# A change to a kernel

A Trainium2 kernel in raw Bass. Each change is traced through the code before it is run; then its result is given, and at the end why.

## The inputs

The reference program's inputs, by name, type and shape:

~~~text
x: float32 [128, 32, 128]
ctx_1024: float32 [128, 257, 128]
mask_BxS2_bk0: bool [128, 257]
mask_Bx1x1xS2_if1: int32 [128, 1, 1, 257]
L0_xattn_g1: float32 [128]
L0_xattn_b1: float32 [128]
L0_xattn_g2: float32 [128]
L0_xattn_b2: float32 [128]
L0_xattn_Wq: float32 [128, 1024]
L0_xattn_Wkv: float32 [128, 2048]
L0_xattn_Wout: float32 [1024, 128]
L0_attn_W_in: float32 [128, 128]
L0_attn_b_in: float32 [128]
L0_attn_W_gate: float32 [128, 128]
L0_attn_b_gate: float32 [128]
L0_attn_forget_lambda: float32 [128]
L0_ffn_w_gate: float32 [384, 128]
L0_ffn_w_up: float32 [384, 128]
L0_ffn_w_down: float32 [128, 384]
L1_xattn_W_q: float32 [128, 128]
L1_xattn_b_q: float32 [128]
L1_xattn_W_k: float32 [128, 128]
L1_xattn_b_k: float32 [128]
L1_xattn_W_v: float32 [128, 128]
L1_xattn_b_v: float32 [128]
L1_xattn_W_o: float32 [128, 128]
L1_xattn_b_o: float32 [128]
L1_attn_W_qkv: float32 [128, 384]
L1_attn_b_qkv: float32 [384]
L1_attn_W_proj: float32 [128, 128]
L1_attn_b_proj: float32 [128]
L1_ffn_gate_w: float32 [16, 128]
L1_ffn_w_gate_up: float32 [16, 128, 128]
L1_ffn_w_down: float32 [16, 64, 128]
L1_ffn_shared_w_gate: float32 [352, 128]
L1_ffn_shared_w_up: float32 [352, 128]
L1_ffn_shared_w_down: float32 [128, 352]
L1_ffn_shared_gate_w: float32 [1, 128]
~~~

## The kernel

This version passes the check below. Parts that the changes do not touch are left out, as marked.

~~~python
from contextlib import ExitStack
import numpy as np
import concourse.bass as bass
from concourse import mybir
F32 = mybir.dt.float32
BF16 = mybir.dt.bfloat16
F32R = mybir.dt.float32r
U8 = mybir.dt.uint8
I32 = mybir.dt.int32
I16 = mybir.dt.int16
ALU = mybir.AluOpType
ACT = mybir.ActivationFunctionType
AX = mybir.AxisListType
ds = bass.ds
P = 128
B, L, D = 128, 32, 128
N_CTX = 257
TOK = B * L
TILES = TOK // P
BPT = P // L
CH = 512
CHUNKS = TOK // CH
H = 16
# ... lines 24 to 26 left out
HG = H // GROUPS
# ... lines 28 to 39 left out
E_N, E_FF = 16, 64
PAIRS = E_N // 2
SH_FF = 352
SH_BLOCKS = [(0, 128), (128, 128), (256, 96)]
# ... lines 44 to 48 left out
def tile_stats(k, t):
    return k.nc.vector.bn_stats(k.stats[:, ds(t, 1), :], k.x[:, ds(t * D, D)])
def ln_stats(k, stack, name, extra=None, sync=None, gpsimd=None):
# ... lines 52 to 59 left out
    with nc.Block() as block:
        @block.vector
        def _(dve):
            if extra is not None:
                nc.vector.bn_stats(stats[:, TILES, :], extra).then_inc(chain, 1)
                dve.wait_ge(chain, 1)
            first = int(extra is not None)
# ... lines 67 to 69 left out
            dve.wait_ge(chain, first + 3)
            nc.vector.tensor_scalar(mean[:], mean_sum[:], 0.5, None, ALU.mult).then_inc(chain, 1)
            nc.vector.scalar_tensor_tensor(mean_diff[:], mean_diff[:], 0.25, mean_diff[:], ALU.mult, ALU.mult).then_inc(chain, 1)
            dve.wait_ge(chain, first + 5)
            nc.vector.scalar_tensor_tensor(var[:], var[:], 1.0 / D, mean_diff[:], ALU.mult, ALU.add).then_inc(chain, 1)
            dve.wait_ge(chain, first + 6)
# ... lines 76 to 87 left out
            if extra is not None:
                nc.vector.tensor_tensor(inner[:], rstd[:], rstd[:], ALU.mult).then_inc(chain, 1)
                dve.wait_ge(chain, first + 11)
                nc.vector.tensor_tensor(var[:], var[:], inner[:], ALU.mult).then_inc(chain, 1)
                dve.wait_ge(chain, first + 12)
                rsqrt(twice, 2, first + 12)
                nc.vector.tensor_tensor(twice[:], twice[:], rstd[:], ALU.mult).then_inc(chain, 1)
                dve.wait_ge(chain, first + 17)
        @block.scalar
        def _(act):
            for n, root in enumerate((rstd,) if extra is None else (rstd, twice)):
# ... lines 99 to 105 left out
def layer_norm_T(k, name, yT):
    nc = k.nc
    with ExitStack() as stack:
# ... lines 109 to 111 left out
        z_ready, turned, copied = k.sem(f"{name}_z_ready"), k.sem(f"{name}_turned"), k.sem(f"{name}_copied")
        with nc.Block() as block:
            @block.vector
            def _(dve):
                with dve.Fori(0, CHUNKS // 4) as g:
# ... lines 117 to 125 left out
            def _(pe):
                pe.sem_inc(turned, 2)
                with pe.Fori(0, CHUNKS // 4) as g:
                    for i in range(4):
                        c, u = g * 4 + i, i % 2
                        pe.wait_ge(z_ready, c + 1)
                        pe.wait_ge(copied, c + 1)
# ... lines 133 to 136 left out
            def _(act):
                act.sem_inc(copied, 2)
                with act.Fori(0, CHUNKS // 4) as g:
                    for i in range(4):
                        c, u = g * 4 + i, i % 2
                        act.wait_ge(turned, c + 3)
                        nc.scalar.activation(yT[:, ds(c * CH, CH)], bank[u][:], ACT.Copy).then_inc(copied, 1)
                act.wait_ge(copied, CHUNKS + 2)
def ln_parts(k, stack, name):
    nc = k.nc
    tile = lambda part: stack.enter_context(nc.sbuf_tensor(f"{name}_{part}", [P, TILES], F32))
    mean, rstd, mean_sum, mean_diff, var, var_eps, inv, error = (tile(part) for part in (
        "mean", "rstd", "mean_sum", "mean_diff", "var", "var_eps", "inv", "error"))
    chain, inv_ready, root_ready = k.sem(f"{name}_chain"), k.sem(f"{name}_inv_ready"), k.sem(f"{name}_root_ready")
    def norm_chain(dve, meanwhile=None):
        stats = k.stats[:, 0:TILES]
# ... lines 153 to 177 left out
def key_order(cols, kt):
    return cols.rearrange("p (j t c) -> p t c j", j=KEY_STEP, t=2)[:, kt]
def setup(k, io):
# ... lines 181 to 183 left out
    k.x = sb("x", [P, TILES * D])
    k.stats = sb("stats", [P, TILES + 1, 6])
# ... lines 186 to 190 left out
    k.head_of_feature = sb("head_of_feature", [P, H])
    k.head_in_group4 = sb("head_in_group4", [P, BPT * HG])
    k.group_of_feature = sb("group_of_feature", [GROUPS, P])
    k.batch_in_tile = sb("batch_in_tile", [P, BPT])
    k.fenwick = sb("fenwick", [P, L])
    k.rank = sb("rank", [P, E_N])
    k.own_value = sb("own_value", [P, D])
    k.ctx_tail = sb("ctx_tail", [B, D])
    k.g1, k.b1, k.g2, k.b2 = (sb(n, [P, D]) for n in ("g1", "b1", "g2", "b2"))
    k.bo, k.bproj = sb("bo", [P, D]), sb("bproj", [P, D])
    k.w_in, k.w_gate = sb("w_inT", [P, P]), sb("w_gateT", [P, P])
    k.wq1, k.wk1, k.wv1, k.wo1 = (sb(n, [P, P]) for n in ("wq1T", "wk1T", "wv1T", "wo1T"))
    k.wqkv, k.wproj = sb("wqkv", [P, 3 * D]), sb("wproj", [P, D])
    k.f_gate, k.f_up, k.f_down = sb("f_gateT", [P, FF0]), sb("f_upT", [P, FF0]), sb("f_downT", [P, FB0, P])
    k.router = sb("router", [P, E_N + 1])
    k.sh_gate, k.sh_up, k.sh_down = sb("sh_gateT", [P, SH_FF]), sb("sh_upT", [P, SH_FF]), sb("sh_downT", [P, 3, D])
    ROWS = 12
    k.cols = sb("cols", [P, ROWS])
    (k.b_in, k.b_gate, k.lam, k.bq1, k.bk1, k.bv1, k.bq2, k.bk2, k.bv2, k.g2c, k.b2c, k.shg) = (
        k.cols[:, j:j + 1] for j in range(ROWS))
    k.xattn0_weights = ExitStack()
    k.A, k.U = (k.xattn0_weights.enter_context(nc.sbuf_tensor(n, [P, H, P], F32)) for n in ("A", "U"))
    with ExitStack() as stack:
        tb = lambda name, shape, dt=F32: stack.enter_context(nc.sbuf_tensor(name, shape, dt))
        rows = tb("rows", [ROWS, D])
        wq0, wkv0, wout0 = tb("wq0", [P, H * DH0]), tb("wkv0", [P, 2 * H * DH0]), tb("wout0", [P, H // 2, D])
        wqT, wkT, wvT = (tb(n, [P, H // 2, P]) for n in ("wq0T", "wk0T", "wv0T"))
        sq = tb("square_weights", [P, 6, P])
        fg, fu, fd = tb("fg", [P, FB0, D]), tb("fu", [P, FB0, D]), tb("fd", [P, FB0, P])
        shg, shu, shd = tb("shg", [P, 3, D]), tb("shu", [P, 3, D]), tb("shd", [P, SH_FF])
        rt = tb("rt", [E_N, D])
        shrow = tb("shrow", [P, P])
        m0, m1 = tb("m0", [B, N_CTX], U8), tb("m1", [B, N_CTX], I32)
        m0b, m1b = tb("m0b", [B, N_CTX], BF16), tb("m1b", [B, N_CTX], BF16)
# ... lines 225 to 269 stand in the diff
        half = lambda t, h: t[DH0 * (h % 2):DH0 * (h % 2 + 1), h // 2, :]
        products = []
        for h in (0, 1, 8, 9):
# ... lines 273 to 279 stand in the diff
        for a, t in ((shg, k.sh_gate), (shu, k.sh_up)):
            for j, (r, m) in enumerate(SH_BLOCKS):
                later_turns.append((t[:, r:r + m].unsqueeze(1), [a[0:m, j, :]]))
        for j, (r, m) in enumerate(SH_BLOCKS):
            later_turns.append((k.sh_down[0:m, j:j + 1, :], [shd[:, r:r + m]]))
        first_product, first_later = len(turns), len(turns) + len(products)
        quant_from = first_later + len(later_turns)
        later_turns.append((k.f_gate[:].rearrange("p (j o) -> p j o", j=FB0), [fg[:, j, :] for j in range(FB0)]))
        later_turns.append((k.f_up[:].rearrange("p (j o) -> p j o", j=FB0), [fu[:, j, :] for j in range(FB0)]))
        later_turns.append((k.f_down[:], [fd[:, j, :] for j in range(FB0)]))
        groups = turns + products + later_turns
        def filled(n):
            dst, srcs = groups[n]
            m = r = P
            if not first_product <= n < first_later:
                m, r = srcs[0].shape[1], srcs[0].shape[0]
            return dst, ps[n % 4][0:m, 0:len(srcs) * r].rearrange("p (n r) -> p n r", r=r)
# ... lines 297 to 316 stand in the diff
                nc.gpsimd.memset(k.minus_rne[:], -RNE)
                nc.gpsimd.memset(k.zero[:], 0.0)
                nc.gpsimd.memset(k.tiny[:], 1e-6).then_inc(consts_ready, 1)
# ... lines 320 to 342 stand in the diff
                    nc.vector.tensor_reduce(qs[:, j, 0, :], blocks(w[:]), AX.X, ALU.max, apply_absolute_value=True)\
                        .then_inc(quant, 1)
                dve.wait_ge(quant, 3)
                nc.vector.tensor_scalar(qs[:, :, 0, :], qs[:, :, 0, :], 1.0 / 7.0, 1e-12, ALU.mult, ALU.max).then_inc(quant, 1)
                dve.wait_ge(quant, 4)
                nc.vector.reciprocal(qs[:, :, 1, :], qs[:, :, 0, :]).then_inc(quant, 1)
                dve.wait_ge(quant, 5)
                flat = lambda a, j: a[:, j, :].rearrange("p (n e) -> p n e", e=WBLK)
                for j, w in enumerate((fg, fu, fd)):
                    nc.vector.tensor_tensor(flat(qt, j), blocks(w[:]), spread(qs[:, j, 1, :]), ALU.mult).then_inc(quant, 1)
                dve.wait_ge(quant, 8)
                nc.vector.tensor_scalar(qt[:], qt[:], RNE, -RNE, ALU.add, ALU.add).then_inc(quant, 1)
# ... lines 355 to 381 stand in the diff
                        pe.wait_ge(copied, n - 3)
                    if first_product <= n < first_later:
                        for j, (lhsT, rhs) in enumerate(srcs):
                            last = nc.tensor.matmul(ps[n % 4][:, j * P:(j + 1) * P], lhsT, rhs, start=True, stop=True)
                    else:
                        m, r = srcs[0].shape[1], srcs[0].shape[0]
                        for j, src in enumerate(srcs):
                            last = nc.tensor.transpose(ps[n % 4][0:m, j * r:(j + 1) * r], src, k.ident[0:r, 0:r])
                    last.then_inc(turned, 1)
def wait(eng, sem, count):
    if not isinstance(count, int) or count > 0:
        eng.wait_ge(sem, count)
def wait_apart(k, eng, sem, count):
    eng.wait_ge(sem, count)
    eng.sem_inc(k.passed, 1)
def run_steps(eng, step, lead, lag=0, rest=8, **place):
    for s in range(-lead, 8):
        step(s // 8, s % 8)
    with eng.bass.Fori(1, (B - rest) // 8, engines=[eng.engine], **place) as g:
        for j in range(8):
            step(g, j)
    for s in range(B - rest, B + lag):
        step(s // 8, s % 8)
def live(g, j, ahead, n=B):
    return not isinstance(g, int) or 0 <= 8 * g + j + ahead < n
def xattn0(k, io):
    nc = k.nc
    with ExitStack() as stack:
        k.latT = stack.enter_context(nc.sbuf_tensor("latT", [P, TOK], F32))
        k.tailT = stack.enter_context(nc.sbuf_tensor("tailT", [P, B], F32))
        sb = lambda name, shape, dt=F32: stack.enter_context(nc.sbuf_tensor(name, shape, dt))
        psum = lambda name: stack.enter_context(nc.psum_tensor(name, [P, CH], F32))
        sem = k.sem
# ... lines 415 to 421 left out
        kept = sb("a_kept", [P, 2, BPT, N_CTX], BF16)
        bias = sb("a_bias", [P, 8, KEYS0])
        qT = sb("a_qT", [P, 2, 2, BPT, H, L], F32R)
# ... lines 425 to 430 left out
        oT = sb("a_oT", [P, H, P])
# ... lines 432 to 438 left out
        stats_ready, mv_ready, var_ready, rstd_ready = sem("a_stats_ready"), sem("a_mv_ready"), sem("a_var_ready"), sem("a_rstd_ready")
# ... lines 440 to 452 left out
        offset = sb("lat_offset", [P, TILES])
        bank, tail_ps = [out_ps[:, u] for u in range(2)], score_ps[0][:, 0:P]
        z2_ready, z2_act, lat_turned, lat_copied, offset_ready = (
            sem(f"lat_{n}") for n in ("z2_ready", "z2_act", "turned", "copied", "offset_ready"))
        lat_scaled, affine_ready, stored = sem("lat_scaled"), sem("lat_affine_ready"), [sem(f"lat_stored{u}") for u in range(2)]
        tail_z, tail_scaled, tail_turned, tail_copied, tail_stored = (
            sem(f"ctx_tail_{n}") for n in ("z", "scaled", "turned", "copied", "stored"))
        wide4 = lambda a: a[:].unsqueeze(1).broadcast_to([P, 4, D])
# ... lines 461 to 469 left out
        def load_raw(sp, g, j):
            sp.dma_start(raw[:, j % 4], io["ctx_1024"][ds(g * 8 + j, 1), 0:2 * P, :].rearrange(
                "b (p t) d -> p (b t) d", t=2)).then_inc(raw_loaded[j % 4], 16)
        def load_kept(sp, t, u):
            sp.dma_start(kept[:, u], k.keep0[ds(t * BPT, BPT), :].unsqueeze(0).broadcast_to([P, BPT, N_CTX])).then_inc(kept_loaded[u], 16)
# ... lines 475 to 478 left out
        def clear(pool):
# ... lines 480 to 482 left out
            for half in (HI, LO):
                nc.gpsimd.tensor_copy(xnT[:, half, :, KEYS0:], k.zero[:].unsqueeze(1).broadcast_to([P, 8, even(KEYS0) - KEYS0]))
            nc.gpsimd.memset(bias[:, :, 2 * P:2 * P + L], 0.0).then_inc(zeroed, 1)
        mean, root, twice = ln_stats(k, stack, "lat_ln", k.ctx_tail[:], first_loads, clear)
        with nc.Block() as block:
            @block.sync
            def _(sp):
                def spread_prob(g, j):
# ... lines 491 to 493 left out
                    for i in range(4):
                        heads = slice(i * L, (i + 1) * L)
                        sp.dma_start(probT[:, n, i].rearrange("p t q -> p (t q)"),
                                     blocks[heads, n].rearrange("c r t g l -> c r (t g l)")).then_inc(probT_loaded[n], 16)
                def step(g, j):
# ... lines 499 to 507 left out
                    if b == 3 and live(g, j, 8):
                        rows = slice(4 * u, 4 * u + 4)
                        batches = ds((t + 2) * BPT, BPT)
                        latents = k.lat_dram[ds((t + 2) * P, P), :].rearrange("(b l) d -> l b d", l=L)
                        for first in (0, P // 2):
                            for r in range(2):
                                sp.dma_start(tail[first + r:first + P // 2:KEY_STEP, rows, :], latents[r * (L // 2):(r + 1) * (L // 2)])\
# ... lines 515 to 530 left out
            def _(pool):
                spread = lambda a: a[:].unsqueeze(1).broadcast_to([P, 2, D])
                def step(g, j):
                    s, t, u, b = g * 8 + j, tile_of(g, j), j // 4, j % 4
                    if live(g, j, 6):
                        n, par = (j + 6) % 8, j % 2
                        pool.wait_ge(z_ready, s + 7)
                        nc.gpsimd.tensor_tensor(xn[:, n], z[:, par], spread(k.g1), ALU.mult).then_inc(scaled, 1)
                        pool.wait_ge(scaled, s + 7)
                        nc.gpsimd.tensor_tensor(xn[:, n], xn[:, n], spread(k.b1), ALU.add).then_inc(xn_ready, 1)
# ... lines 541 to 565 left out
                nc.gpsimd.tensor_tensor(last_row[:, 0, :], last_row[:, 0, :], k.g1[:], ALU.mult).then_inc(tail_scaled, 1)
                pool.wait_ge(tail_scaled, 1)
                nc.gpsimd.tensor_tensor(last_row[:, 1, :], last_row[:, 0, :], k.b1[:], ALU.add).then_inc(tail_scaled, 1)
                for c in range(CHUNKS):
                    pool.wait_ge(lat_scaled, c + 1)
                    nc.gpsimd.tensor_tensor(lat[:, c % 2], lat[:, c % 2], wide4(k.b2), ALU.add).then_inc(affine_ready, 1)
# ... lines 572 to 576 left out
            def _(dve):
                def mask(g, j, grp):
# ... lines 579 to 599 left out
                def step(g, j):
# ... lines 601 to 606 left out
                    if live(g, j, 7):
# ... lines 608 to 611 left out
                        last.then_inc(stats_ready, 1)
# ... lines 613 to 620 left out
                    if live(g, j, 7):
                        par = (j + 1) % 2
                        wait_apart(k, dve, stats_ready, s + 8)
# ... lines 624 to 643 left out
                    if b == 0 and live(g, j, -1):
                        wait_apart(k, dve, x_added, t)
                        tile_stats(k, t - 1).then_inc(x_stats_ready, 1)
                nc.vector.scalar_tensor_tensor(offset[:], mean[:, 0:TILES], -1.0, twice[:, 0:TILES], ALU.mult, ALU.mult).then_inc(offset_ready, 1)
# ... lines 648 to 650 left out
                for c in range(CHUNKS):
# ... lines 652 to 661 left out
                    nc.vector.tensor_tensor(lat[:, u], z2[:, u], wide4(k.g2), ALU.mult).then_inc(lat_scaled, 1)
# ... lines 663 to 668 left out
                dve.wait_ge(x_stats_ready, TILES)
            @block.scalar
            def _(act):
# ... lines 672 to 676 left out
                def normalise(g, j):
                    act.wait_ge(rinv_ready, g * 8 + j + 3)
                    for grp in range(GROUPS):
                        part = prob[:, j % 2, grp, 0:KEYS0]
# ... lines 681 to 725 left out
            def _(pe):
# ... lines 727 to 746 left out
                def tail_values(g, j):
                    if j % 4 == 0:
                        pe.wait_ge(tail_loaded[j // 4], (g + 1) * 80)
                    for half in range(2):
                        part = slice(half * (P // 2), (half + 1) * (P // 2))
# ... lines 752 to 761 left out
                def step(g, j):
# ... lines 763 to 769 left out
                    if b == 0 and live(g, j, -1):
                        pe.wait_ge(oT_ready, s)
                        wait(pe, xnT_ready, s + 5 if live(g, j, 4) else B)
# ... lines 773 to 806 left out
def rglru0(k, io):
    nc = k.nc
    PAIR = 2 * CH
    with ExitStack() as stack:
        sb = lambda name, shape: stack.enter_context(nc.sbuf_tensor(name, shape, F32))
        psum = lambda name: stack.enter_context(nc.psum_tensor(name, [P, CH], F32))
        sem = k.sem
# ... lines 814 to 826 left out
        z_ready, turned, copied, gates_done, in_read, gates_read = (
            sem(f"r_{n}") for n in ("z_ready", "turned", "copied", "gates_done", "in_read", "gates_read"))
# ... lines 829 to 831 left out
        with nc.Block() as block:
            @block.vector
            def _(dve):
# ... lines 835 to 883 left out
                def copy(c):
                    dve.wait_ge(turned, c + 1)
                    nc.vector.tensor_copy(chunk(yT, c), ln_ps[c % 2][:]).then_inc(copied, 1)
# ... lines 887 to 987 left out
            def _(pool):
                def drive(c):
                    pool.wait_ge(copied, c + 1)
                    pool.wait_ge(rooted, c + 1)
                    nc.gpsimd.tensor_tensor(chunk(beta, c), chunk(beta, c), chunk(yT, c), ALU.mult).then_inc(drive_ready, 1)
                def clear(c):
                    pool.wait_ge(squared, c // 2 + 1)
                    nc.gpsimd.tensor_copy(chunk(alpha, c).rearrange("p (b l) -> p b l", l=L)[:, :, 0:1],
                                          k.zero[:].unsqueeze(1).broadcast_to([P, CH // L, 1])).then_inc(cleared, 1)
# ... lines 997 to 1003 left out
            def _(pe):
                def turn(c):
                    pe.wait_ge(z_ready, c + 1)
                    wait(pe, copied, c - 1)
# ... lines 1008 to 1010 left out
                def gates(c):
                    pe.wait_ge(copied, c + 1)
# ... lines 1013 to 1043 left out
def ffn0(k, io):
    nc = k.nc
    W = 2 * CH
    ITEMS = FB0 * TOK // W
    SLOTS = 3
    SIG = 192.0
    SIG_MAX = SIG + 65535.0 / 65536
    with ExitStack() as stack:
        sb = lambda name, shape, dt=F32: stack.enter_context(nc.sbuf_tensor(f"f_{name}", shape, dt))
        psum = lambda name: stack.enter_context(nc.psum_tensor(f"f_{name}", [P, CH], F32))
        sem = lambda name: k.sem(f"f_{name}")
# ... lines 1055 to 1057 left out
        part = sb("part", [P, SLOTS, W])
        rows = sb("rows", [P, 2, P])
# ... lines 1060 to 1086 left out
        copied = {"up": sem("up_copied"), "gate": sem("gate_copied")}
# ... lines 1088 to 1102 left out
        with nc.Block() as block:
            @block.scalar
            def _(act):
# ... lines 1106 to 1120 left out
                def sigmoid(n):
                    wait(act, gs_ready, n - SLOTS + 1)
                    act.wait_ge(g_scaled, n + 1)
                    nc.scalar.activation(part[:, n % SLOTS, :], low(item(all_gate, n)), ACT.Sigmoid, scale=step_of(UG, 1)).then_inc(sig_ready, 1)
# ... lines 1125 to 1150 left out
                for c in range(CHUNKS):
                    if c + 1 < CHUNKS:
                        upper_half(c + 1)
                    for n, t, ps, w in sides:
                        for j in range(FB0):
                            act.wait_ge(done[n], c * FB0 + j + 1)
                            nc.scalar.activation(chunk(t[:, j], c), ps[j][:], ACT.Copy, scale=step_of(Y)).then_inc(copied[n], 1)
# ... lines 1158 to 1181 left out
            def _(pool):
# ... lines 1183 to 1185 left out
                for c in range(1, CHUNKS):
                    pool.wait_ge(y_hi, c + 1)
                    nc.gpsimd.tensor_tensor(chunk(yT, c), chunk(yT, c), k.minus_rne[:].broadcast_to([P, CH]), ALU.add).then_inc(y_clean, 1)
# ... lines 1189 to 1192 left out
            def _(dve):
# ... lines 1194 to 1224 left out
                def find_scale(i, maxima, factor=None):
# ... lines 1226 to 1228 left out
                    nc.vector.tensor_copy(rows[:, 0:n], q[:, 0].unsqueeze(2).broadcast_to([P, n, P])).then_inc(ready, 1)
# ... lines 1230 to 1247 left out
                def max_side(i, c):
                    n, t, ps, w = sides[i]
                    dve.wait_ge(copied[n], (c + 1) * FB0)
# ... lines 1251 to 1334 left out
            def _(pe):
# ... lines 1336 to 1348 left out
                def products(c):
# ... lines 1350 to 1354 left out
                    for n, t, ps, w in sides:
                        for j in range(FB0):
                            wait(pe, copied[n], (c - 1) * FB0 + j + 1)
# ... lines 1358 to 1381 left out
def xattn1(k, io):
    nc = k.nc
    sem = k.sem
    with ExitStack() as stack:
# ... lines 1386 to 1394 left out
        projected, copied, tail_loaded, tail_turned, tail_ready, v_copied, v_stored, bv_ready, bv_done, bo_ready, k_copied = (
            sem(f"b_pre_{n}") for n in ("projected", "copied", "tail_loaded", "tail_turned", "tail_ready",
# ... lines 1397 to 1422 left out
        kept_loaded, v_rows_loaded = ([sem(f"b_{n}_loaded{u}") for u in range(2)] for n in ("kept", "v_rows"))
# ... lines 1424 to 1438 left out
        with nc.Block() as block:
            @block.sync
            def _(sp):
# ... lines 1442 to 1470 left out
                sp.dma_start(tail[:], io["ctx_1024"][:, N_CTX - 1, :]).then_inc(tail_loaded, 16)
# ... lines 1472 to 1481 left out
            def _(pool):
                def keys(t, u, loads):
                    slots = slice(4 * u, 4 * u + 4)
                    wait_apart(k, pool, kept_loaded[u], loads * 16)
                    nc.gpsimd.tensor_scalar(bias[:, slots, :], kept[:, u], NEG0, -NEG0, ALU.mult, ALU.add)
                    pool.wait_ge(k_copied, 1)
                    nc.gpsimd.tensor_copy(kT[:, slots, N_CTX - 1:N_CTX], k_tail[:, ds(t * BPT, BPT)].unsqueeze(2)).then_inc(keys_ready, 1)
                def queries(t, u):
                    pool.wait_ge(copied, t // 4 + 1 if isinstance(t, int) else CHUNKS)
# ... lines 1491 to 1494 left out
                def step(g, j):
                    s, t, u, b = g * 8 + j, tile_of(g, j), j // 4, j % 4
                    if live(g, j, 1):
                        pool.wait_ge(rinv_ready, s + 2)
                        wait(pool, out_ready, s)
                        nc.gpsimd.tensor_tensor(weight[:, (j + 1) % 2].rearrange("p (g f) -> p g f", g=GROUPS),
                                                k.own_value[:].rearrange("p (g f) -> p g f", g=GROUPS),
                                                rinv[:, (j + 1) % 8, :].unsqueeze(2).broadcast_to([P, GROUPS, L]), ALU.mult).then_inc(weight_ready, 1)
                    if live(g, j, 4):
                        n, rows = (j + 4) % 4, (j + 4) // 4 % 2
                        if n == 0:
                            pool.wait_ge(v_rows_loaded[rows], (g + (j + 4) // 8 + 1) * 16)
                        pool.wait_ge(exped, (s + 5) * 4)
                        nc.gpsimd.tensor_tensor(last_part[:, (j + 4) % 8].rearrange("p (g f) -> p g f", g=GROUPS),
                                                v_rows[:, rows, n].rearrange("p (g f) -> p g f", g=GROUPS),
                                                prob[:, n, :, N_CTX - 1:N_CTX].broadcast_to([P, GROUPS, L]), ALU.mult).then_inc(last_ready, 1)
# ... lines 1511 to 1516 left out
                    if b == 2 and live(g, j, 0):
# ... lines 1518 to 1520 left out
                        nc.gpsimd.tensor_tensor(xt, xt, k.bo[:], ALU.add).then_inc(biased, 1)
# ... lines 1522 to 1525 left out
            def _(dve):
                def mask(g, j, grp):
# ... lines 1528 to 1544 left out
                def step(g, j):
# ... lines 1546 to 1557 left out
                    if b == 0 and live(g, j, -1):
# ... lines 1559 to 1563 left out
                        tile_stats(k, t - 1).then_inc(x_stats_ready, 1)
# ... lines 1565 to 1570 left out
                nc.vector.tensor_copy(bv[:], k.bv1.broadcast_to([P, P])).then_inc(bv_ready, 1)
                for c in range(CHUNKS):
# ... lines 1573 to 1581 left out
                    if c == 6:
# ... lines 1583 to 1585 left out
                        nc.vector.tensor_tensor(k.bo[:], bv_ps, k.bo[:], ALU.add).then_inc(bo_ready, 1)
                run_steps(dve, step, LEAD, LAG, REST)
                dve.wait_ge(x_stats_ready, TILES)
            @block.scalar
            def _(act):
# ... lines 1591 to 1612 left out
                def step(g, j):
# ... lines 1614 to 1616 left out
                    if live(g, j, 7) or live(g, j, 0):
                        first = W0 if live(g, j, 0) else C0
                        end = C0 + 2 * P if live(g, j, 7) else C0
                        act.wait_ge(in_turned, s + 8)
                        nc.scalar.activation(turned_in[:, (j + 7) % 8, first:end], in_ps[:, first:end], ACT.Copy).then_inc(in_copied, 1)
# ... lines 1622 to 1624 left out
                def queries(c):
                    act.wait_ge(projected, c + 1)
                    nc.scalar.activation(q_all[:, c * CH:(c + 1) * CH], q_ps[c % 2][:], ACT.Identity, bias=k.bq1).then_inc(copied, 1)
# ... lines 1628 to 1639 left out
            def _(pe):
                def score(g, j):
# ... lines 1642 to 1649 left out
                    for grp in range(GROUPS):
                        rows = slice(grp * 32, grp * 32 + 32)
                        last = nc.tensor.matmul(score_ps[grp][:, 0:N_CTX], qbd[rows, tile, n], kT[rows, (j + 5) % 8, :], start=True, stop=True)
                    last.then_inc(scored, 1)
                def values(g, j, kt):
                    if kt == 0:
                        pe.wait_ge(probT_loaded[pair_slot(j)], pair_loads(g, j))
                    for grp in range(GROUPS):
                        rows = slice(grp * 32, grp * 32 + 32)
# ... lines 1659 to 1704 left out
                def queries(c):
                    pe.wait_ge(ln_copied, c + 1)
                    wait(pe, copied, c - 1)
# ... lines 1708 to 1728 left out
                pe.wait_ge(copied, CHUNKS)
# ... lines 1730 to 1740 left out
def attn1(k, io):
    nc = k.nc
    sem = k.sem
    POOL_HEADS = 12
    split, loads = moe_weights(k, io)
    with ExitStack() as stack:
# ... lines 1747 to 1771 left out
        with nc.Block() as block:
            @block.sync
            def _(sp):
                for target, source in loads:
                    sp.dma_start(target(w_raw), source).then_inc(w_loaded, 16)
                sp.wait_ge(w_loaded, 16 * len(loads))
            @block.gpsimd
            def _(pool):
                def step(g, u):
# ... lines 1781 to 1790 left out
                    if live_tile(g, u, 4):
                        xt = k.x[:, ds((t + 4) * D, D)]
                        wait(pool, z_ready, t + 5)
                        nc.gpsimd.tensor_tensor(xt, xt, k.bproj[:], ALU.add).then_inc(biased, 1)
# ... lines 1795 to 1800 left out
            def _(dve):
                def step(g, u):
# ... lines 1803 to 1820 left out
                    if live_tile(g, u, 3):
                        dve.wait_ge(v_done, t + 4)
                        nc.vector.tensor_tensor(v[:, (u + 3) % 4], v_ps[:].rearrange("p (b d) -> p b d", d=D),
                                                k.own_value[:].unsqueeze(1).broadcast_to([P, BPT, D]), ALU.mult).then_inc(v_ready, 1)
                    if live_tile(g, u, -2):
                        wait_apart(k, dve, x_added, t - 1)
                        tile_stats(k, t - 2).then_inc(x_stats_ready, 1)
# ... lines 1828 to 1840 left out
                def mask_rows():
                    nc.vector.tensor_copy(query_row[:].rearrange("p (b l) -> p b l", l=L),
                                          k.ident[0:L, 0:L].unsqueeze(1).broadcast_to([L, BPT, L])).then_inc(rows_ready, 1)
                    nc.vector.tensor_copy(mask_row[:], k.fenwick[0:L, :].unsqueeze(1).broadcast_to([L, H, L])).then_inc(rows_ready, 1)
                norm_chain(dve, mask_rows)
                run_tiles(dve, step, LEAD, LAG)
                dve.wait_ge(x_stats_ready, TILES)
            @block.scalar
            def _(act):
                def step(g, u):
# ... lines 1851 to 1881 left out
                    if isinstance(g, int) and (-1 <= t < 4 or TILES - 8 <= t < TILES - 3):
                        n = t + 1 if t < 4 else t - (TILES - 8) + 5
                        act.wait_ge(w_loaded, 16 * len(loads))
# ... lines 1885 to 1888 left out
            def _(pe):
                def step(g, u):
# ... lines 1891 to 1895 left out
                    if live_tile(g, u, 1):
# ... lines 1897 to 1903 left out
                        for b in range(BPT):
                            rows = slice(b * L, (b + 1) * L)
# ... lines 1906 to 1908 left out
                    if live_tile(g, u, -2):
                        pe.wait_ge(oT_ready, t - 1)
                        nc.tensor.matmul(proj_ps[:, D:2 * D], oT[:], k.wproj[:], start=True, stop=True).then_inc(proj_done, 1)
# ... lines 1912 to 1917 left out
                    if live_tile(g, u, 3):
# ... lines 1919 to 1922 left out
                        nc.tensor.matmul(qk_ps[:, P:2 * P], k.wqkv[:, D:2 * D], y[:, n, :, 0, :], start=True, stop=True).then_inc(qk_done, 1)
# ... lines 1924 to 1932 left out
                    if live_tile(g, u, 0):
# ... lines 1934 to 1936 left out
                        for grp in range(GROUPS):
                            for b in range(BPT):
                                rows = slice(b * L, (b + 1) * L)
                                cols = slice(grp * HG * DH1, (grp + 1) * HG * DH1)
# ... lines 1941 to 1947 left out
        last = nc.tensor.matmul(out, w(a), x(b), start=(start and n == 0), stop=(stop and n == len(PASSES) - 1))
    return last
def moe_weights(k, io):
# ... lines 1951 to 1954 left out
    last = SH_BLOCKS[2][1]
# ... lines 1956 to 1965 left out
    loads = [(lambda raw: per_expert(raw, 0), gate_up[:, :, 0:E_FF]), (lambda raw: per_expert(raw, 1), gate_up[:, :, E_FF:2 * E_FF]),
             (lambda raw: raw[:, 2, :].rearrange("p (n d) -> p n d", d=D), io["L1_ffn_w_down"].rearrange("(p e) f d -> (e f) p d", e=2))]
    return split, loads
def moe1(k, io):
    nc = k.nc
    sem = k.sem
    SHARED = len(SH_BLOCKS)
# ... lines 1973 to 1978 left out
    with ExitStack() as stack:
# ... lines 1980 to 1985 left out
        rest, marked, first, second = (sb(f"m_{n}", [P, TILES, E_N]) for n in ("rest", "marked", "first", "second"))
# ... lines 1987 to 1999 left out
        z_act, z_dve, z_turned, copied, y_hi, y_lo, routed, gathered, offset_ready, comb_zeroed = (
            sem(f"m_{n}") for n in ("z_act", "z_dve", "z_turned", "copied", "y_hi", "y_lo", "routed", "gathered", "offset_ready", "comb_zeroed"))
        chain, exped, comb_turned = ([sem(f"m_{n}{part}") for part in range(2)] for n in ("chain", "exped", "comb_turned"))
# ... lines 2003 to 2010 left out
        rows = lambda j: SH_BLOCKS[j][1] if j < SHARED else P
# ... lines 2012 to 2038 left out
        with nc.Block() as block:
            @block.sync
            def _(sp):
                def store_weights(part):
                    tiles = tiles_of(part)
                    sp.wait_ge(comb_turned[part], 1)
                    for i in range(BPT):
                        sp.dma_start(k.comb_dram[i, :, tiles.start * L:tiles.stop * L],
                                     combT[i * L:i * L + COLS, tiles, :].rearrange("e t l -> e (t l)")).then_inc(comb_stored, 16)
# ... lines 2048 to 2079 left out
            def _(pe):
# ... lines 2081 to 2087 left out
                def route(c):
                    pe.wait_ge(copied, c + 1)
# ... lines 2090 to 2142 left out
            def _(act):
# ... lines 2144 to 2158 left out
                def exps(part):
                    tiles = tiles_of(part)
                    act.wait_ge(chain[part], 12)
                    nc.scalar.activation(powers[:, 0, tiles], gap[:, tiles], ACT.Exp)
                    nc.scalar.activation(powers[:, 1, tiles], logits[:, tiles, E_N], ACT.Exp, scale=-1.0).then_inc(exped[part], 1)
# ... lines 2164 to 2174 left out
                for c in range(CHUNKS):
                    act.wait_ge(z_turned, c + 1)
                    wait(act, routed, c - 1)
                    nc.scalar.activation(yT[:, c % 2, :], ln_ps[c % 2][:], ACT.Copy).then_inc(copied, 1)
# ... lines 2179 to 2197 left out
            def _(dve):
# ... lines 2199 to 2205 left out
                def low_half(c):
                    dve.wait_ge(y_hi, c + 1)
                    cols = slice(c * CH, (c + 1) * CH)
# ... lines 2209 to 2214 left out
                def route(part, op):
                    tiles = tiles_of(part)
# ... lines 2217 to 2221 left out
                    if op == 0:
                        dve.wait_ge(gathered, AHEAD if part == 0 else CHUNKS)
                    else:
                        dve.wait_ge(chain[part], op)
# ... lines 2226 to 2239 left out
                    if op == 12:
                        dve.wait_ge(exped[part], 1)
# ... lines 2242 to 2258 left out
                def turn_weights(part):
                    tiles = tiles_of(part)
# ... lines 2261 to 2319 left out
def build(nc, io, out):
# ... lines 2321 to 2325 left out
    def sem(name):
        k.in_use.append(nc.alloc_semaphore(name=name))
        return k.in_use[-1]
    k.sem = sem
# ... lines 2330 to 2345 left out
def constants():
# ... lines 2347 to 2352 left out
    c["c_batch_in_tile"] = (p[:, None] // L == np.arange(BPT)).astype(np.float32)
    fenwick = np.zeros((L, L), bool)
# ... lines 2355 to 2364 left out
    c["c_fenwick"] = np.tile(np.where(fenwick, 0.0, -NEG0), (HG, 1)).astype(np.float32)
    c["c_rank"] = np.tile(E_N - np.arange(E_N), (P, 1)).astype(np.float32)
    return c
def kernel(**inputs):
# ... lines 2369 to 2373 left out
    arrays, io = {}, {}
    for name, a in {**inputs, **constants()}.items():
# ... lines 2376 to 2379 left out
        io[name] = nc.dram_tensor(f"in_{name}", a.shape, _mybir.dt.from_np(a.dtype), kind="ExternalInput").ap()
# ... lines 2381 to 2384 left out
~~~

## The check

Each version is built for the chip and then run in the instruction-level simulator with its race detector on. The run must end, and the outputs must be finite and agree with the reference within bounds. A version can fail by a data race, a semaphore race, a deadlock, NaN or inf, wrong values, a read of memory that it has not written, or a refusal by the build. The simulator fills memory that was never written with NaN and refuses most reads of bytes that still belong to an earlier tile.

## Change 1, to the kernel above

~~~diff
--- before.py
+++ after.py
@@ -225,45 +225,42 @@
         qs = tb("qs", [P, 3, 2, FB0 * D // WBLK])
         qt = tb("qt", [P, 3, FB0 * D])
         ps = [stack.enter_context(nc.psum_tensor(f"setup_ps{j}", [P, CH], F32)) for j in range(4)]
-        first_loaded, loaded, pool_loaded, x_loaded = k.sem("first_weights_loaded"), k.sem("weights_loaded"), k.sem("weights_loaded_pool"), k.sem("x_loaded")
+        wq_loaded, wkv_loaded, wout_loaded, ffn_loaded, mask_loaded, turned_loaded, loaded = (
+            k.sem(f"{n}_loaded") for n in ("wq", "wkv", "wout", "ffn_weights", "mask", "turned_weights", "constants"))
+        XPART = TILES // 4
+        x_loaded = [k.sem(f"x_loaded{part}") for part in range(4)]
         ident_ready, consts_ready = k.sem("ident_ready"), k.sem("consts_ready")
         quant, quant_ready = k.sem("quant_chain"), k.sem("weights_quantised")
         turned, copied = k.sem("weights_turned"), k.sem("weights_copied")
         stats_ready = k.sem("x_stats_ready")
         rows_ready, mask_ready, mask_stored = k.sem("shared_gate_column"), k.sem("mask_ready"), k.sem("mask_stored")
-        first = [(wkv0[:], io["L0_xattn_Wkv"]), (wq0[:], io["L0_xattn_Wq"]),
-                 (wout0[:], io["L0_xattn_Wout"].rearrange("(p r) d -> r p d", r=P))]
-        loads = [
+        row = lambda ap: ap.rearrange("(a d) -> a d", a=1)
+        from_dram = lambda n: row(io[n]).broadcast_to([P, D])
+        act_turned = [(sq[:, j, :], io[n]) for j, n in enumerate(
+            ("L0_attn_W_in", "L0_attn_W_gate", "L1_xattn_W_q", "L1_xattn_W_k", "L1_xattn_W_v", "L1_xattn_W_o"))]
+        act_turned.append((rt[:], io["L1_ffn_gate_w"]))
+        sync_turned = [(shd[:], io["L1_ffn_shared_w_down"])]
+        for a, n in ((shg, "L1_ffn_shared_w_gate"), (shu, "L1_ffn_shared_w_up")):
+            sync_turned.append((a[:, 0:2, :], io[n][0:2 * P, :].rearrange("(j p) d -> p j d", p=P)))
+            sync_turned.append((a[0:SH_BLOCKS[2][1], 2, :], io[n][2 * P:2 * P + SH_BLOCKS[2][1], :]))
+        for j, n in enumerate(("L0_attn_b_in", "L0_attn_b_gate", "L0_attn_forget_lambda", "L1_xattn_b_q", "L1_xattn_b_k", "L1_xattn_b_v")):
+            sync_turned.append((rows[j:j + 1, :], row(io[n])))
+        sync_turned.append((rows[6:9, :], io["L1_attn_b_qkv"].rearrange("(a d) -> a d", a=3)))
+        sync_turned.append((rows[9:10, :], row(io["L0_xattn_g2"])))
+        sync_turned.append((rows[10:11, :], row(io["L0_xattn_b2"])))
+        sync_turned.append((rows[11:12, :], io["L1_ffn_shared_gate_w"]))
+        masks = [(m0[:], io["mask_BxS2_bk0"].bitcast(U8).rearrange("(b s) -> b s", b=B)), (m1[:], io["mask_Bx1x1xS2_if1"].rearrange("b o u s -> b (o u s)"))]
+        by_pool = [(k.ctx_tail[:], io["ctx_1024"][:, N_CTX - 1, :]), (k.g1[:], from_dram("L0_xattn_g1")), (k.b1[:], from_dram("L0_xattn_b1")),
+                   (k.batch_in_tile[:], io["c_batch_in_tile"]), (k.rank[:], io["c_rank"])]
+        by_sync = [
+            (k.g2[:], from_dram("L0_xattn_g2")), (k.b2[:], from_dram("L0_xattn_b2")),
+            (k.wqkv[:], io["L1_attn_W_qkv"]), (k.wproj[:], io["L1_attn_W_proj"]),
             (k.head_of_feature[:], io["c_head_of_feature"]), (k.head_in_group4[:], io["c_head_in_group4"]),
-            (k.group_of_feature[:], io["c_group_of_feature"]),
-            (k.batch_in_tile[:], io["c_batch_in_tile"]), (k.fenwick[:], io["c_fenwick"]),
-            (k.rank[:], io["c_rank"]),
+            (k.group_of_feature[:], io["c_group_of_feature"]), (k.fenwick[:], io["c_fenwick"]),
             (k.own_value[:], io["c_own_value"]),
-            (k.ctx_tail[:], io["ctx_1024"][:, N_CTX - 1, :]),
-            (k.wqkv[:], io["L1_attn_W_qkv"]), (k.wproj[:], io["L1_attn_W_proj"]),
-            (fg[:], io["L0_ffn_w_gate"].rearrange("(j p) d -> p j d", p=P)),
-            (fu[:], io["L0_ffn_w_up"].rearrange("(j p) d -> p j d", p=P)),
-            (fd[:].rearrange("p j d -> p (j d)"), io["L0_ffn_w_down"]),
-            (shd[:], io["L1_ffn_shared_w_down"]), (rt[:], io["L1_ffn_gate_w"]),
-            (m0[:], io["mask_BxS2_bk0"].bitcast(U8).rearrange("(b s) -> b s", b=B)), (m1[:], io["mask_Bx1x1xS2_if1"].rearrange("b o u s -> b (o u s)")),
+            (k.bo[:], from_dram("L1_xattn_b_o")), (k.bproj[:], from_dram("L1_attn_b_proj")),
         ]
-        for j, n in enumerate(("L0_attn_W_in", "L0_attn_W_gate", "L1_xattn_W_q", "L1_xattn_W_k", "L1_xattn_W_v", "L1_xattn_W_o")):
-            loads.append((sq[:, j, :], io[n]))
-        for a, n in ((shg, "L1_ffn_shared_w_gate"), (shu, "L1_ffn_shared_w_up")):
-            for j, (r, m) in enumerate(SH_BLOCKS):
-                loads.append((a[0:m, j, :], io[n][r:r + m, :]))
-        row = lambda ap: ap.rearrange("(a d) -> a d", a=1)
-        for n, a in (("L0_xattn_g1", k.g1), ("L0_xattn_b1", k.b1), ("L0_xattn_g2", k.g2), ("L0_xattn_b2", k.b2),
-                     ("L1_xattn_b_o", k.bo), ("L1_attn_b_proj", k.bproj)):
-            loads.append((a[:], row(io[n]).broadcast_to([P, D])))
-        for j, n in enumerate(("L0_attn_b_in", "L0_attn_b_gate", "L0_attn_forget_lambda", "L1_xattn_b_q", "L1_xattn_b_k", "L1_xattn_b_v")):
-            first.append((rows[j:j + 1, :], row(io[n])))
-        first.append((rows[6:9, :], io["L1_attn_b_qkv"].rearrange("(a d) -> a d", a=3)))
-        first.append((rows[9:10, :], row(io["L0_xattn_g2"])))
-        first.append((rows[10:11, :], row(io["L0_xattn_b2"])))
-        first.append((rows[11:12, :], io["L1_ffn_shared_gate_w"]))
-        by_sync, by_pool = loads[0::4] + loads[1::4] + loads[2::4], loads[3::4]
-        turns = [(k.cols[:].unsqueeze(1), [rows[:]])]
+        turns = []
         for w, base, t in ((wq0, 0, wqT), (wkv0, 0, wkT), (wkv0, H * DH0, wvT)):
             for h in range(0, H // 2, 4):
                 turns.append((t[:, h:h + 4, :], [w[:, base + (h + j) * P:base + (h + j + 1) * P] for j in range(4)]))
@@ -273,7 +270,7 @@
             heads = range(h, h + 8, 2)
             products.append((k.A[:, h:h + 7:2, :], [(half(wqT, i), half(wkT, i)) for i in heads]))
             products.append((k.U[:, h:h + 7:2, :], [(half(wvT, i), half(wout0, i)) for i in heads]))
-        later_turns = []
+        later_turns = [(k.cols[:].unsqueeze(1), [rows[:]])]
         for j, a in enumerate((k.w_in, k.w_gate, k.wq1, k.wk1, k.wv1, k.wo1)):
             later_turns.append((a[:].unsqueeze(1), [sq[:, j, :]]))
         later_turns.append((k.router[:, 0:E_N].unsqueeze(1), [rt[:]]))
@@ -297,20 +294,29 @@
         with nc.Block() as block:
             @block.sync
             def _(sp):
-                sp.dma_start(k.x[:].rearrange("p (t d) -> p t d", d=D),
-                             io["x"].rearrange("(t b) l d -> (b l) t d", b=BPT)).then_inc(x_loaded, 16)
-                for dst, src in first[1::2]:
-                    sp.dma_start(dst, src).then_inc(first_loaded, 16)
+                def load_x(part):
+                    tiles = slice(part * XPART, (part + 1) * XPART)
+                    sp.dma_start(k.x[:].rearrange("p (t d) -> p t d", d=D)[:, tiles, :],
+                                 io["x"].rearrange("(t b) l d -> (b l) t d", b=BPT)[:, tiles, :]).then_inc(x_loaded[part], 16)
+                sp.dma_start(wq0[:], io["L0_xattn_Wq"]).then_inc(wq_loaded, 16)
+                load_x(0)
+                load_x(1)
+                for w, n in ((fg, "L0_ffn_w_gate"), (fu, "L0_ffn_w_up")):
+                    sp.dma_start(w[:], io[n].rearrange("(j p) d -> p j d", p=P)).then_inc(ffn_loaded, 16)
+                sp.dma_start(fd[:].rearrange("p j d -> p (j d)"), io["L0_ffn_w_down"]).then_inc(ffn_loaded, 16)
+                for dst, src in sync_turned:
+                    sp.dma_start(dst, src).then_inc(turned_loaded, 16)
+                load_x(2)
+                load_x(3)
                 for dst, src in by_sync:
                     sp.dma_start(dst, src).then_inc(loaded, 16)
                 sp.wait_ge(mask_ready, 2)
                 sp.dma_start(k.keep0, m0b[:]).then_inc(mask_stored, 16)
                 sp.dma_start(k.keep1, m1b[:]).then_inc(mask_stored, 16)
+                sp.wait_ge(loaded, 16 * (len(by_sync) + len(by_pool)))
                 sp.wait_ge(mask_stored, 32)
             @block.gpsimd
             def _(pool):
-                for dst, src in by_pool:
-                    pool.dma_start(dst, src).then_inc(pool_loaded, 16)
                 nc.gpsimd.memset(k.ident[:], 0.0).then_inc(ident_ready, 1)
                 nc.gpsimd.memset(k.minus_half[:], -0.5)
                 nc.gpsimd.memset(k.rne[:], RNE)
@@ -320,23 +326,28 @@
                 pool.wait_ge(ident_ready, 1)
                 nc.gpsimd.affine_select(out=k.ident[:], in_=k.ident[:], compare_op=ALU.not_equal, fill=1.0, base=0,
                                         pattern=[[-1, P]], channel_multiplier=1).then_inc(ident_ready, 1)
+                for dst, src in masks:
+                    pool.dma_start(dst, src).then_inc(mask_loaded, 16)
+                for dst, src in by_pool:
+                    pool.dma_start(dst, src).then_inc(loaded, 16)
                 pool.wait_ge(ident_ready, 2)
                 pool.wait_ge(consts_ready, 1)
             @block.vector
             def _(dve):
-                dve.wait_ge(x_loaded, 16)
-                with dve.Fori(0, TILES // 4) as g:
-                    for j in range(4):
-                        last = tile_stats(k, g * 4 + j)
+                def stats_of(part):
+                    dve.wait_ge(x_loaded[part], 16)
+                    for t in range(part * XPART, (part + 1) * XPART):
+                        last = tile_stats(k, t)
                     last.then_inc(stats_ready, 1)
-                dve.wait_ge(stats_ready, TILES // 4)
-                dve.wait_ge(loaded, 16 * len(by_sync))
-                dve.wait_ge(pool_loaded, 16 * len(by_pool))
+                stats_of(0)
+                stats_of(1)
+                dve.wait_ge(mask_loaded, 16 * len(masks))
                 nc.vector.tensor_copy(m0b[:, 0:2 * P].rearrange("b (r c) -> b c r", c=L), m0[:, 0:2 * P].rearrange("b (c r) -> b c r", c=L))
                 nc.vector.tensor_copy(m0b[:, 2 * P:N_CTX], m0[:, 2 * P:N_CTX]).then_inc(mask_ready, 1)
                 nc.vector.tensor_scalar(m1b[:, 0:2 * P].rearrange("b (r c) -> b c r", c=L), m1[:, 0:2 * P].rearrange("b (c r) -> b c r", c=L),
                                         0.0, None, ALU.not_equal)
                 nc.vector.tensor_scalar(m1b[:, 2 * P:N_CTX], m1[:, 2 * P:N_CTX], 0.0, None, ALU.not_equal).then_inc(mask_ready, 1)
+                dve.wait_ge(ffn_loaded, 48)
                 blocks = lambda a: a.rearrange("p j (n e) -> p (j n) e", e=WBLK)
                 spread = lambda a: a.unsqueeze(2).broadcast_to([P, FB0 * D // WBLK, WBLK])
                 for j, w in enumerate((fg, fu, fd)):
@@ -355,27 +366,34 @@
                 dve.wait_ge(quant, 9)
                 for j, w in enumerate((fg, fu, fd)):
                     nc.vector.tensor_tensor(blocks(w[:]), flat(qt, j), spread(qs[:, j, 0, :]), ALU.mult).then_inc(quant_ready, 1)
-                dve.wait_ge(copied, 1)
+                stats_of(2)
+                stats_of(3)
+                dve.wait_ge(copied, first_later + 1)
                 nc.vector.tensor_copy(k.router[:, E_N:E_N + 1], k.shg).then_inc(rows_ready, 1)
                 dve.wait_ge(rows_ready, 1)
+                dve.wait_ge(stats_ready, 4)
             @block.scalar
             def _(act):
-                for dst, src in first[0::2]:
-                    act.dma_start(dst, src).then_inc(first_loaded, 16)
+                act.dma_start(wkv0[:], io["L0_xattn_Wkv"]).then_inc(wkv_loaded, 16)
+                act.dma_start(wout0[:], io["L0_xattn_Wout"].rearrange("(p r) d -> r p d", r=P)).then_inc(wout_loaded, 16)
+                for dst, src in act_turned:
+                    act.dma_start(dst, src).then_inc(turned_loaded, 16)
                 for n in range(len(groups)):
                     act.wait_ge(turned, n + 1)
                     nc.scalar.activation(*filled(n), ACT.Copy).then_inc(copied, 1)
                 act.wait_ge(copied, len(groups))
             @block.tensor
             def _(pe):
-                pe.wait_ge(first_loaded, 16 * len(first))
                 pe.wait_ge(ident_ready, 2)
+                pe.wait_ge(wq_loaded, 16)
                 for n, (dst, srcs) in enumerate(groups):
+                    if n == H // 8:
+                        pe.wait_ge(wkv_loaded, 16)
                     if n == first_product:
+                        pe.wait_ge(wout_loaded, 16)
                         pe.wait_ge(copied, first_product)
                     if n == first_later:
-                        pe.wait_ge(loaded, 16 * len(by_sync))
-                        pe.wait_ge(pool_loaded, 16 * len(by_pool))
+                        pe.wait_ge(turned_loaded, 16 * (len(act_turned) + len(sync_turned)))
                     if n == quant_from:
                         pe.wait_ge(quant_ready, 3)
                     if n >= 4:
~~~

### Trace

1. Hunks in diff order.
 - Semaphores and lists: `first_loaded`, `loaded`, `pool_loaded` and `x_loaded` become seven load semaphores plus `x_loaded[0..3]`. Load lists become `act_turned`, `sync_turned`, `masks`, `by_pool` and `by_sync`. `turns` loses the cols entry.
 - `later_turns` now begins with the cols entry.
 - sync: `wq0`, x parts 0 and 1, ffn weights, `sync_turned`, x parts 2 and 3, `by_sync`; a new wait on `loaded`.
 - gpsimd: its DMAs move after the `affine_select`; the masks come first.
 - vector: the `Fori` over tiles becomes `stats_of(part)`; waits are narrowed; `copied` wait becomes `first_later + 1`.
 - scalar: loads `wkv0`, `wout0`, `act_turned`.
 - tensor: staged waits on `wq_loaded`, `wkv_loaded`, `wout_loaded`, `turned_loaded`.

2. Is every buffer of the old lists still loaded? Old `first`: `wkv0` and `wout0` are on act, `wq0` on sync. Rows 0 to 5, 6:9, 9, 10 and 11 are in `sync_turned`, twelve rows in all. Old `loads`: head_of_feature, head_in_group4, group_of_feature, fenwick, own_value, wqkv, wproj, g2, b2, bo and bproj are in `by_sync` (11). ctx_tail, g1, b1, batch_in_tile and rank are in `by_pool` (5). fg, fu and fd go on `ffn_loaded`; sq and rt are in `act_turned` (6 + 1 = 7); m0 and m1 are in `masks`. Nothing is missing.

3. Are the merged shared-expert loads the same bytes? `a[:, 0:2, :]` takes rows 0:256 as `(j p) d -> p j d`, so j = 0 holds rows 0 to 127 and j = 1 rows 128 to 255. `a[0:96, 2, :]` takes rows 256 to 351. That equals `SH_BLOCKS` (0,128), (128,128), (256,96). The later turn reads `a[0:m, j, :]`, with m = 96 for j = 2, so partitions 96 to 127 of block 2 are not read. `sync_turned` counts 1 + 4 + 6 + 1 + 1 + 1 + 1 = 15.

4. Group numbering. `turns` has H // 2 = 8 head pairs in steps of 4 for each of wqT, wkT and wvT: groups 0,1 read `wq0`; 2,3 and 4,5 read `wkv0`. `first_product` = 6. Products: h in (0, 1, 8, 9), two each, make 8, so `first_later` = 14. Cols is group 14, and `quant_from` is computed after the turned entries are appended, so it counts cols.

5. Does PE read a weight before it lands? n = 0: `pe.wait_ge(wq_loaded, 16)` is met only by the `wq0` DMA. n = 2: `if n == H // 8` gives 2, the first reader of `wkv0`. n = 6: `wout_loaded` 16 and `copied` 6 precede the first product, which reads `wqT`, `wkT`, later `wvT` and `wout0`; copies 0 to 5 wrote exactly those transposes. n = 14: `turned_loaded` is awaited at 16 * 22 = 352, the sum of 7 act and 15 sync increments of 16. The quant groups wait for `quant_ready` 3, which follows the DVE rewrite of fg, fu, fd. Each read has a closing wait.

6. PSUM reuse: `ps[n % 4]` is rewritten under `copied >= n - 3`. At n = 4 that is 1, the copy of group 0; at n = 14 it is 11, the copy of group 10, which used bank 14 % 4 = 2. Moving cols keeps the rule. `filled(14)`: m = 128, r = 12, destination [128, 1, 12], PSUM slice 12 columns; shapes agree. For 6 to 13 the test `first_product <= n < first_later` stays true.

7. Is `k.shg` read too early? It is column 11 of `k.cols`, written by the scalar copy of group 14. That copy raises `copied` to 15. `dve.wait_ge(copied, first_later + 1)` is 15. The old value 1 would have been wrong after the move, and it was changed with it. `k.router[:, E_N]` is disjoint from the `0:E_N` columns written by ACT.

8. The statistics. XPART = 32 / 4 = 8. Part 0 covers tiles 0 to 7, columns 0 to 1023; part 3 covers 24 to 31. Each part's DMA has its own semaphore with a single increment of 16, so no other DMA can fill the count. `stats_of` waits, then runs 8 `tile_stats`, and the last raises `stats_ready`. Four parts give 4, matching `dve.wait_ge(stats_ready, 4)`. All four x DMAs are awaited. DMA of part 1 writes other columns than those part 0 reads.

9. Masks and quantisation on DVE. `mask_loaded` is awaited at 32 = both mask DMAs before m0 and m1 are read. Then `ffn_loaded` 48 = three DMAs of 16 before the `tensor_reduce` over fg, fu, fd. Both are full totals; the Trainium skill says only the full sum of a shared DMA semaphore shows that all data landed, and no wait here takes a partial sum.

10. Who orders the constants for later phases? The DVE waits on `loaded` and `pool_loaded` are gone. SP has `sp.wait_ge(loaded, 16 * (len(by_sync) + len(by_pool)))` = 16 * 16 = 256 before its block ends. No instruction printed inside this block reads those buffers. Later phases start after the block. Thus ctx_tail, g1 and the rest are ordered by that wait.

11. `loaded` is now raised from both the sync queue and the gpsimd queue, which the old code kept on two semaphores. Is the sum still 256? The skill's DMA page has either path add the whole 16 per DMA, one by 16 engines, the other by the k engines plus the sequencer's remainder. So the arithmetic holds. The same page advises dedicating a semaphore, zero at the first DMA use, but states no refusal of the mix. Whether the builder objects cannot be seen in the code; this remains the residual risk.

12. Deadlock. SP issues every load before its first wait, `mask_ready` 2. DVE reaches the masks after x parts 0 and 1 and the pool's mask DMAs, which wait only for pool's own memset. The chain after is ffn loads, quantisation, `quant_ready`, x parts 2 and 3, then `copied` 15. PE needs `quant_ready` only after group 14 and the other turned groups; ACT needs `turned` alone. DVE raises `quant_ready` before waiting on `copied`, so there is no cycle.

13. Operand rules and names. GpSimd DMAs copy U8 to U8 and I32 to I32, with no transpose. `row` is defined before `from_dram`, and `from_dram` before its calls. `ident_ready` 2 still gates PE. Seven semaphores are added net in `setup`; how `k.in_use` is recycled is left out. SBUF allocation in the printed hunks does not grow.

14. Weighing: no printed access is unordered, no count is off. The riskiest new access is the DVE read of `k.shg` after cols moved to group 14, closed by `dve.wait_ge(copied, first_later + 1)`. The mixed use of `loaded` is the remaining doubt, where a refusal or a semaphore complaint would show. The forecast is a pass.

Verdict before the run: it passes the check (chance of passing: 77 in 100).

### Result

The version failed with a semaphore race.

~~~text
SemaphoreRace: SP (I-75) increments semaphore 106:constants_loaded from 80 to 96 and is not ordered after Pool (I-391)'s wait for it >= 80, which can be met by Pool (I-105) (incremented it to 16), Pool (I-106) (incremented it to 32), Pool (I-107) (incremented it to 48), Pool (I-108) (incremented it to 64), Pool (I-109) (incremented it to 80) and also by Pool (I-106) (incremented it to 32), Pool (I-107) (incremented it to 48), Pool (I-108) (incremented it to 64), Pool (I-109) (incremented it to 80) and this update: on hardware the wait may pass after either.
~~~

## Trying a fix

The message concerns `constants_loaded`, the variable `loaded`. Pool's own increments are I-105 to I-109, the five `by_pool` DMAs: 5 * 16 = 80. SP's I-75 is one of the 11 `by_sync` DMAs, taking 80 to 96. Nothing orders it after Pool's wait I-391 for 80, or after the increments that wait counts, so an SP update can stand in for one of Pool's. The change set this off by putting `loaded` in Pool's `then_inc`; step 11 checked only SP's total of 256. No printed Pool line makes the wait; it is likely a generated or left-out one for Pool's own DMAs. A repair needs a semaphore that only Pool's constant DMAs raise, with SP waiting for both totals. `mask_loaded` is Pool-only already; `turned_loaded` has no Pool DMA, and its only printed wait takes the full 352.

~~~diff
--- before.py
+++ after.py
@@ -230,4 +230,5 @@
         XPART = TILES // 4
         x_loaded = [k.sem(f"x_loaded{part}") for part in range(4)]
+        pool_loaded = k.sem("constants_loaded_pool")
         ident_ready, consts_ready = k.sem("ident_ready"), k.sem("consts_ready")
         quant, quant_ready = k.sem("quant_chain"), k.sem("weights_quantised")
@@ -314,5 +315,6 @@
                 sp.dma_start(k.keep0, m0b[:]).then_inc(mask_stored, 16)
                 sp.dma_start(k.keep1, m1b[:]).then_inc(mask_stored, 16)
-                sp.wait_ge(loaded, 16 * (len(by_sync) + len(by_pool)))
+                sp.wait_ge(loaded, 16 * len(by_sync))
+                sp.wait_ge(pool_loaded, 16 * len(by_pool))
                 sp.wait_ge(mask_stored, 32)
             @block.gpsimd
@@ -330,5 +332,5 @@
                     pool.dma_start(dst, src).then_inc(mask_loaded, 16)
                 for dst, src in by_pool:
-                    pool.dma_start(dst, src).then_inc(loaded, 16)
+                    pool.dma_start(dst, src).then_inc(pool_loaded, 16)
                 pool.wait_ge(ident_ready, 2)
                 pool.wait_ge(consts_ready, 1)
~~~

Pool's wait for 80 then falls on a semaphore whose only increments are the five it counts, and SP's 176 on `loaded` is the full sum of 11 DMAs. Both waits stand before the SP block ends, so later phases keep their ordering. One semaphore is added, and a limit on them or its reuse through `k.in_use` is not visible. A later fault may have been hidden, but the other new waits take full totals, so a pass is likely. Chance of passing: 87 in 100.

The patched version passed the check.

The run confirms the split of `loaded`; the patched version was not run on a chip. It cures the fault and adds no surplus order: SP still waits for all 16 DMAs. Given up are one semaphore and the merged count. The source of Pool's wait stays a guess. "The other new waits take full totals" is false for `copied`, awaited at 15.

## Why change 1 failed

A wait for at least a count is safe from an increment that it did not count, and that can stand in for one it counted, only if that increment is ordered after the wait or after the increments it did count. For Pool's wait for 80, the message shows SP's I-75 to be an increment ordered after neither. Before the change `pool_loaded` kept SP's DMAs out of Pool's count. On a chip, by the skill's DMA page, Pool's wait could pass early; SP's 256 still covered all the data, so harm is unclear.

The trace in hindsight. Step 11 visited the place and checked "Is the sum still 256?". It recalled the advice to dedicate a semaphore and left the mix as "the residual risk"; step 14 even named a semaphore complaint as the remaining doubt, but neither step looked for a wait that the mix could break. Step 14's forecast of a pass was false.

The printed diff gave the warning: the removed lines kept `loaded` for SP and `pool_loaded` for Pool, and the change merged them. Asking whether Pool's 80 can be reached without all five Pool loads gives yes at once: nothing orders SP's `loaded` DMAs against Pool's. That a wait for 80 exists is shown by the message; no printed line writes it out.

Step 9's "no wait here takes a partial sum" holds for the mask and ffn waits it treats; the same question was not put to `loaded` in the built program, where one wait takes 80 of 256. Step 5's `turned_loaded`, shared by the scalar and SP queues and awaited in print only at 352, also stands in the patched version; sharing under a full-total wait was not what failed. The other recounts, 15, 352 and 256, hold.

To carry over. When a change merges the semaphores of two queues, take every wait on the merged one, and allow for a wait in the built program that no printed line writes out, such as one for a single queue's own share. An increment that a wait did not count, and that can stand in for one it counted, races with it if it is ordered neither after the wait nor after the increments that the wait counted. A wait for the full total leaves no such increment.
